# A change to a kernel

A Trainium2 kernel in raw Bass. Each change is traced through the code before it is run; then its result is given, and at the end why.

## The inputs

From the reference program:

~~~python
kernel_name = 'mk_macaron_d1_jaxref_r4_77af8a'
~~~

The reference program's inputs, by name, type and shape:

~~~text
L0_attn_hidden_states: float32 [8, 512, 256]
L0_attn_Wq: float32 [256, 256]
L0_attn_bq: float32 [256]
L0_attn_Wk: float32 [256, 256]
L0_attn_bk: float32 [256]
L0_attn_Wv: float32 [256, 256]
L0_attn_bv: float32 [256]
L0_attn_Wo: float32 [256, 256]
L0_attn_bo: float32 [256]
L0_attn_pos_bias: float32 [16, 128, 128]
L0_ffn_macro_w: float32 [256, 4]
L0_ffn_micro_w: float32 [4, 256, 2]
L0_ffn_gate_w: float32 [8, 256, 512]
L0_ffn_up_w: float32 [8, 256, 512]
L0_ffn_down_w: float32 [8, 512, 256]
~~~

## The kernel

This version passes the check below. Parts that the changes do not touch are left out, as marked.

~~~python
import concourse.bass as bass
from concourse import mybir
from contextlib import ExitStack
F32 = mybir.dt.float32
I32 = mybir.dt.int32
ALU = mybir.AluOpType
ACT = mybir.ActivationFunctionType
AX = mybir.AxisListType
P = 128
B, S, D = 8, 512, 256
T = B * S
NT = T // P
TB = S // P
DC = D // P
F = 512
FC = F // P
G, E = 4, 2
NEXP = G * E
NS = NT + G - 1
NR = G + NEXP
C_W, C_MEAN, C_RSTD, C_TOK, RW = D, D + 2, D + 3, D + 4, D + 5
CAP = T + P
SPARE = G * CAP
H, HD = 16, 16
W, STRIDE = 128, 64
NWIN = (S - W) // STRIDE + 1
HQ = 4
NQ = H // HQ
UNITS = NWIN * NQ
HS = 2 * HD
NB = 4
HC = P // HD
LN_EPS = 1e-5
TOPK_EPS = 1e-9
BIG = 3.0e38
OPEN = 1
NORM_STEPS, ROUTE_STEPS, TABLE_STEPS = 3, 21, 18
CONSTS = 6 + 2 * G + 3 + 3
NPROJ = 2 * DC + TB
ATTN_LOADS = 9
SHIFTS = NWIN - 1
def macaron_kernel(nc, x_in, Wq, bq, Wk, bk, Wv, bv, Wo, bo, pos_bias, macro_w, micro_w, gate_w, up_w, down_w, out):
    ctx = ExitStack()
    with ctx:
        def sb(name, shape, dt=F32):
            return ctx.enter_context(nc.sbuf_tensor(name, shape, dt))
        def sem(name):
            return ctx.enter_context(nc.semaphore(name))
        sorted_rows = nc.dram_tensor("sorted_rows", [SPARE + P, RW], F32, kind="Internal").ap()
        mid = nc.dram_tensor("mid", [T + (G + 1) * P, D], F32, kind="Internal").ap()
        wgu = sb("wgu", [P, 2 * DC * NEXP * F])
        wd = sb("wd", [P, FC, NEXP, D])
        wg = wgu[:, 0:DC * NEXP * F].rearrange("p (c e f) -> p c e f", c=DC, e=NEXP)
        wu = wgu[:, DC * NEXP * F:].rearrange("p (c e f) -> p c e f", c=DC, e=NEXP)
        big = sb("big", [P, NS * RW])
        tiles = big[:, :].rearrange("p (t r) -> p t r", r=RW)
        tiles_i = big[:, :].bitcast(I32).rearrange("p (t r) -> p t r", r=RW)
        km = big[:, 0:H * S].rearrange("p (h s) -> p h s", h=H)
        ident = sb("ident", [P, P])
        tri = sb("tri", [P, P])
        ones = sb("ones", [P, P])
# ... lines 62 to 98 left out
        tile_group = sb("tile_group", [P, NS], I32)
        tile_start = sb("tile_start", [P, NS], I32)
        xn = sb("xn", [P, D])
        xt = sb("xt", [P, DC, P])
        sl = sb("sl", [P, E, F])
        hb = sb("hb", [P, E, F])
        ht = sb("ht", [P, E, F])
        yt = sb("yt", [P, D])
        yidx = sb("yidx", [P, 1], I32)
        at = [0]
        def part(*shape):
            n = 1
            for k in shape:
                n *= k
            v = wgu[:, at[0]:at[0] + n]
            at[0] += n
            names = "abcd"[:len(shape)]
            if len(shape) > 1:
# ... lines 117 to 140 left out
        bank = [ctx.enter_context(nc.psum_tensor(f"bank{i}", [P, 512], F32)) for i in range(8)]
        const_made, spare_written = sem("const_made"), sem("spare_written")
        x_loaded = [sem("x_loaded0"), sem("x_loaded1")]
        wr_loaded, w_loaded, w_reloaded = sem("wr_loaded"), sem("w_loaded"), sem("w_reloaded")
# ... lines 145 to 148 left out
        scattered = [sem("scattered0"), sem("scattered1")]
        totals_done, table_step, tables_ready, pads_scattered = (sem("totals_done"), sem("table_step"),
                                                                 sem("tables_ready"), sem("pads_scattered"))
        xs_loaded, xn_ready, xt_psum, xt_ready = sem("xs_loaded"), sem("xn_ready"), sem("xt_psum"), sem("xt_ready")
        gu_done, silu_done, h_ready = sem("gu_done"), sem("silu_done"), sem("h_ready")
        ht_psum, ht0_ready, ht1_ready = sem("ht_psum"), sem("ht0_ready"), sem("ht1_ready")
        d_done, y_ready, y_scattered, y_free = sem("d_done"), sem("y_ready"), sem("y_scattered"), sem("y_free")
        aw_loaded, apads_made, nbias_ready, qb_ready, icount_made = (
            sem("aw_loaded"), sem("apads_made"), sem("nbias_ready"), sem("qb_ready"), sem("icount_made"))
# ... lines 158 to 164 left out
        ctx_zero, acc_done, o_done, res_ready = sem("ctx_zero"), sem("acc_done"), sem("o_done"), sem("res_ready")
        batch_open, unit_open, scatter_open = sem("batch_open"), sem("unit_open"), sem("scatter_open")
        def prep_use(b):
            return b * 2 + (B - 1) if type(b) is not int else (B if b == 0 else B + 2 * b - 1)
        def route_use(b):
            return b * 2 + (B + 2) if type(b) is not int or b < B - 1 else 3 * B - 1
        def flat(v):
            return v.rearrange("p a d -> p (a d)")
        def steps(u):
            return SIDE.get(u, ())
        SIDE = {0: ("stats_route",), 1: ("norm_route",), 3: ("turn_route",), 4: ("copy_route",), 6: ("logits",),
                7: ("stats_prep",), 8: ("choose",), 9: ("norm_prep",), 10: ("rank",), 12: ("place",), 15: ("turn_prep",), 16: ("copy_prep",), 18: ("k0",), 19: ("k0_copy",),
                20: ("k1",), 21: ("k1_copy",)}
        block = ctx.enter_context(nc.Block())
        @block.sync
        def _(sp):
            sp.sem_inc(km_loaded, OPEN)
            def load_x(r, par):
                sp.dma_start(stage[:, par, :, 0:D], x_in[bass.ds(r, 1)].rearrange("a (t p) d -> p (a t) d", p=P)
                             if type(r) is not int else x_in[r].rearrange("(t p) d -> p t d", p=P)).then_inc(x_loaded[par], 16)
            load_x(0, 0)
            load_x(1, 1)
# ... lines 187 to 196 left out
            def ffn(n):
                t0 = n * NS
                sp.wait_ge(tables_ready, n + 1)
                sp.wait_ge(spare_written, 16)
                sp.wait_ge(scattered[0], 16 * TB * (B // 2 + n * B))
                sp.wait_ge(scattered[1], 16 * TB * (B // 2))
                sp.wait_ge(pads_scattered, 16 * G * (n + 1))
                def load(j):
                    at_ = tile_start[0:1, bass.ds(j, 1)] if type(j) is not int else tile_start[0:1, j:j + 1]
                    row = sp.value_load(at_, min_val=0, max_val=SPARE)
                    dst = tiles[:, j, :] if type(j) is int else flat(tiles[:, bass.ds(j, 1), :])
                    sp.dma_start(dst, sorted_rows[bass.ds(row, P), :]).then_inc(xs_loaded, 16)
                load(0)
                with sp.Fori(1, NS) as j:
                    sp.wait_ge(xs_loaded, (j + t0) * 16)
                    load(j)
            ffn(0)
            sp.wait_ge(apads_made, 2)
            sp.dma_start(wq_s, Wq.rearrange("(c p) n -> p c n", p=P)).then_inc(aw_loaded, 16)
            sp.dma_start(wk_s, Wk.rearrange("(c p) n -> p c n", p=P)).then_inc(aw_loaded, 16)
            sp.dma_start(wv_s, Wv.rearrange("(c p) n -> p c n", p=P)).then_inc(aw_loaded, 16)
            sp.dma_start(nbias, pos_bias.rearrange("h q k -> q h k")).then_inc(aw_loaded, 16)
            sp.dma_start(bv_s, bv.partition_broadcast(P)).then_inc(aw_loaded, 16)
            sp.dma_start(qkb[:, 0, :], bq.rearrange("(c p) -> p c", p=P), allow_slow_non_contiguous=True).then_inc(aw_loaded, 16)
            sp.dma_start(qkb[:, 1, :], bk.rearrange("(c p) -> p c", p=P), allow_slow_non_contiguous=True).then_inc(aw_loaded, 16)
            sp.dma_start(wo_s, Wo.rearrange("(c p) n -> p c n", p=P)).then_inc(aw_loaded, 16)
            sp.dma_start(bo_s, bo.partition_broadcast(P)).then_inc(aw_loaded, 16)
            def rows_of(b):
                if type(b) is int:
                    return mid[b * S:(b + 1) * S, :].rearrange("(t p) d -> p t d", p=P)
                return mid[bass.ds(b * S, S), :].rearrange("(t p) d -> p t d", p=P)
            def load_batch(b):
                sp.dma_start(xb, rows_of(b)).then_inc(xb_loaded, 16)
# ... lines 230 to 239 left out
            def batch(b, last):
                if not last:
                    sp.wait_ge(xa_ready, (prep_use(b) + 1) * TB)
                    load_batch(b + 1)
                sp.wait_ge(scattered[0], b * (16 * TB) + 16 * TB * (B // 2))
                sp.dma_start(stage[:, 0, :, 0:D], rows_of(b)).then_inc(res_loaded, 16)
                if not last:
                    sp.wait_ge(s_done, b * UNITS + UNITS + OPEN)
                    mask_keys(b + 1)
                    shift_values(b + 1)
# ... lines 250 to 255 left out
                batch(b, False)
            batch(B - 1, True)
            sp.wait_ge(res_ready, B * TB + OPEN)
            for e in range(NEXP):
                sp.dma_start(wg[:, :, e, :], gate_w[e].rearrange("(c p) f -> p c f", p=P)).then_inc(w_reloaded, 16)
                sp.dma_start(wu[:, :, e, :], up_w[e].rearrange("(c p) f -> p c f", p=P)).then_inc(w_reloaded, 16)
            ffn(1)
            sp.wait_ge(y_scattered, 16 * NS * 2)
        @block.gpsimd
        def _(pool):
# ... lines 266 to 281 left out
            def power(k, src, dst):
                pool.wait_ge(var_ready, k + 1)
                pool.tensor_tensor(dst, src, mhalf[:], ALU.pow).then_inc(rstd_ready, 1)
            def scatter(r, k, par):
                pool.wait_ge(rstd_ready, k + 1)
                pool.wait_ge(pos_ready, r + 1)
                pool.sem_inc(scatter_open, 1)
                for t in range(TB):
                    pool.indirect_dma_start(sorted_rows, bass.IndirectOffsetOnAxis(ap=pos[:, par, t:t + 1], axis=0),
                                            stage[:, par, t, :], None).then_inc(scattered[par], 16)
            def scatter_pads(n):
                pool.wait_ge(tables_ready, n + 1)
                for g in range(G):
                    pool.indirect_dma_start(sorted_rows, bass.IndirectOffsetOnAxis(ap=pad_pos[:, g:g + 1], axis=0),
                                            pads[:, g, :], None).then_inc(pads_scattered, 16)
            def ffn(n, dst):
                def put(j):
                    pool.wait_ge(y_ready, j + (n * NS + 1) + OPEN)
                    pool.sem_inc(scatter_open, 1)
                    pool.indirect_dma_start(dst, bass.IndirectOffsetOnAxis(ap=yidx[:, 0:1], axis=0),
                                            yt[:], None).then_inc(y_scattered, 16)
                    pool.wait_ge(y_scattered, (j + (n * NS + 1)) * 16)
                    pool.sem_inc(y_free, 1)
                with pool.Fori(0, NS) as j:
                    put(j)
# ... lines 307 to 315 left out
            scatter(B - 1, B - 1, 1)
            scatter_pads(0)
            ffn(0, mid)
            pool.memset(va[:], 0.0).then_inc(apads_made, 1)
            pool.memset(km[:], 0.0).then_inc(apads_made, 1)
            last_block = S // STRIDE - 1
            over = [(1 if k in (0, last_block) else 2) + (1 if k >= last_block - 1 else 0) for k in range(last_block + 1)]
            for n in range(NWIN):
                for half in range(2):
                    pool.wait_ge(*((icount_made, 2 * n + half) if n or half else (apads_made, 2)))
                    pool.memset(inv_count[half * STRIDE:(half + 1) * STRIDE, n:n + 1],
                                (2.0 if n == NWIN - 1 else 1.0) / over[n + half]).then_inc(icount_made, 1)
# ... lines 328 to 330 left out
            def batch(b, first_, last):
                def accumulate(n):
                    pool.wait_ge(ct_ready, b * NWIN + (n + 1))
                    pool.wait_ge(acc_done if n else ctx_zero, b * NWIN + n if n else b + 1)
                    win = ctxt[:, :, n * STRIDE:n * STRIDE + W]
                    pool.tensor_tensor(win, win, ct[:, n % 2], ALU.add).then_inc(acc_done, 1)
                pool.wait_ge(o_done, b * TB + OPEN)
                pool.sem_inc(batch_open, 1)
                pool.memset(ctxt[:], 0.0).then_inc(ctx_zero, 1)
                if not first_:
                    power(route_use(b - 1), ln_t[:, 5, :], stage[:, 0, :, C_RSTD])
                accumulate(0)
                if not last:
                    power(prep_use(b + 1), ln_t[:, 5, :], ln_t[:, 4, :])
                accumulate(1)
                if not first_:
                    scatter(b + (B - 1), route_use(b - 1), 0)
                for n in range(2, NWIN):
                    accumulate(n)
                    if n == NWIN - 3:
                        pool.wait_ge(res_loaded, (b + 1) * 16)
                        pool.tensor_tensor(stage[:, 0, :, 0:D], stage[:, 0, :, 0:D],
                                           bo_s.unsqueeze(1).to_broadcast([P, TB, D]), ALU.add).then_inc(res_biased, 1)
# ... lines 354 to 360 left out
            ffn(1, out)
        @block.scalar
        def _(act):
            act.sem_inc(ht0_ready, OPEN)
            for e in range(NEXP):
                act.dma_start(wg[:, :, e, :], gate_w[e].rearrange("(c p) f -> p c f", p=P)).then_inc(w_loaded, 16)
                act.dma_start(wu[:, :, e, :], up_w[e].rearrange("(c p) f -> p c f", p=P)).then_inc(w_loaded, 16)
                act.dma_start(wd[:, :, e, :], down_w[e].rearrange("(c p) n -> p c n", p=P)).then_inc(w_loaded, 16)
            def copy_xnt(k):
                act.wait_ge(xnt_psum, k * DC + (1 + OPEN))
                nc.scalar.copy(xnt[:, 0, :], bank[6][:]).then_inc(xnt0_ready, 1)
            def exp_logits(r, lg):
                act.wait_ge(logits_done, r + 1)
                nc.scalar.activation(ex[:], lg[:, 0:TB * NR].rearrange("p (t r) -> p t r", r=NR),
                                     ACT.Exp, scale=-1.0).then_inc(ex_ready, 1)
            def ffn(n):
                t0 = n * NS
                def silu(j, e, first_=False):
                    act.wait_ge(gu_done, j * E + (t0 * E + e + 1))
                    if not first_:
                        act.wait_ge(h_ready, j * E + (t0 * E + e - 1))
                    nc.scalar.activation(sl[:, e], bank[2 * e][:], ACT.Silu).then_inc(silu_done, 1)
                def copy_xt(j):
                    act.wait_ge(xt_psum, j + (t0 + 1) + OPEN)
                    nc.scalar.copy(xt[:], bank[7][:, 0:D].rearrange("p (c t) -> p c t", c=DC)).then_inc(xt_ready, 1)
                def copy_ht(j):
                    act.wait_ge(ht_psum, j * E + (t0 * E + 1))
                    nc.scalar.copy(ht[:, 0], bank[4][:]).then_inc(ht0_ready, 1)
                nc.scalar.preload_act_table(ACT.Silu)
                copy_xt(0)
                silu(0, 0, True)
                silu(0, 1, True)
                copy_xt(1)
                copy_ht(0)
                with act.Fori(1, NS - 1) as j:
                    silu(j, 0)
                    silu(j, 1)
                    copy_xt(j + 1)
                    copy_ht(j)
                silu(NS - 1, 0)
                silu(NS - 1, 1)
                copy_ht(NS - 1)
            nc.scalar.preload_act_table(ACT.Exp)
            copy_xnt(0)
            with act.Fori(0, B - 1) as r:
                exp_logits(r, bank[2])
                copy_xnt(r + 1)
            exp_logits(B - 1, bank[2])
            ffn(0)
            nc.scalar.preload_act_table(ACT.Exp)
            act.wait_ge(aw_loaded, 16 * ATTN_LOADS)
            nc.scalar.mul(qkb[:, 2, :], qkb[:, 0, :], -1.0 / HD ** 0.5).then_inc(qb_ready, 1)
            act.wait_ge(qb_ready, 1)
            def copy_q(b):
                for m in range(DC):
# ... lines 416 to 423 left out
            def batch(b, first_, last):
                for u in range(UNITS):
                    n, q = divmod(u, NQ)
                    act.wait_ge(sb_ready, b * UNITS + (u + 1))
                    if u >= NB:
                        act.wait_ge(pt_psum, b * UNITS + (u - NB + 1))
                    for h in range(HQ):
                        a = nc.scalar.activation(prob[:, u % NB, h], sbias[:, u % NB, h], ACT.Exp,
                                                 bias=nmax[:, u % NB, h:h + 1], scale=-1.0,
                                                 accum_out=rsum[:, n % 2, q * HQ + h:q * HQ + h + 1])
                    a.then_inc(p_ready, 1)
                    if q == 1 and n:
                        copy_values(b, n - 1)
                    for s in steps(u):
                        if s == "copy_route" and not first_:
                            copy_xnt(route_use(b - 1))
                        if s == "logits" and not first_:
                            exp_logits(b + (B - 1), bank[6])
                        if s == "copy_prep" and not last:
                            copy_xnt(prep_use(b + 1))
                copy_values(b, NWIN - 1)
                if not last:
                    copy_q(b + 1)
# ... lines 447 to 456 left out
        def _(pe):
            for s in (xnt_psum, xt_psum, s_done, o_done):
                pe.sem_inc(s, OPEN)
            def transpose(dst, src):
                return nc.tensor.transpose(dst, src, ident[:])
            def turn_batch(k):
                pe.wait_ge(xa_ready, k * TB + TB)
                for c in range(DC):
                    for t in range(TB):
                        tr = transpose(bank[6 + c][:, t * P:(t + 1) * P], xa[:, t, c * P:(c + 1) * P])
                    tr.then_inc(xnt_psum, 1)
            def logits(r, k, lg):
                pe.wait_ge(xnt0_ready, k + 1)
                pe.wait_ge(xnt1_ready, k + 1)
                for t in range(TB):
                    for c in range(DC):
                        mm = nc.tensor.matmul(lg[:, t * NR:(t + 1) * NR], xnt[:, c, t * P:(t + 1) * P], wr[:, c, :],
                                              start=(c == 0), stop=(c == DC - 1))
                mm.then_inc(logits_done, 1)
            def rank(r, rk):
                pe.wait_ge(oh_ready, r + 1)
                nc.tensor.matmul(rk[:, 0:TB * G], tri[:], oh[:].rearrange("p t g -> p (t g)"), start=True, stop=False)
                nc.tensor.matmul(rk[:, 0:TB * G], ones[:], seen[:, 0:TB].rearrange("p t g -> p (t g)"),
                                 start=False, stop=True).then_inc(rank_done, 1)
            def ffn(n, tot):
                t0 = n * NS
                nc.tensor.matmul(tot[:, 0:G], ones[:], seen[:, TB], start=True, stop=True).then_inc(totals_done, 1)
                def tx(j):
                    pe.wait_ge(xn_ready, j + (t0 + 1))
                    pe.wait_ge(xt_ready, j + t0)
                    for c in range(DC):
                        tr = transpose(bank[7][:, c * P:(c + 1) * P], xn[:, c * P:(c + 1) * P])
                    tr.then_inc(xt_psum, 1)
                def gate_up(j, g, e, first_=False):
                    pe.wait_ge(xt_ready, j + (t0 + 1))
                    if not first_:
                        pe.wait_ge(h_ready, j * E + (t0 * E + e - 1))
                    for bk_, w in ((bank[2 * e], wg), (bank[2 * e + 1], wu)):
                        for c in range(DC):
                            mm = nc.tensor.matmul(bk_[:], xt[:, c, :], flat(w[:, c, bass.ds(g * E + e, 1), :]),
                                                  start=(c == 0), stop=(c == DC - 1))
                    mm.then_inc(gu_done, 1)
                def th(j, e):
                    pe.wait_ge(h_ready, j * E + (t0 * E + e + 1))
                    pe.wait_ge((ht0_ready, ht1_ready)[e], j + t0 + OPEN)
                    for f in range(FC):
                        tr = transpose(bank[4 + e][:, f * P:(f + 1) * P], hb[:, e, f * P:(f + 1) * P])
                    tr.then_inc(ht_psum, 1)
                def down(j, g, e):
                    pe.wait_ge((ht0_ready, ht1_ready)[e], j + (t0 + 1) + OPEN)
                    if e == 0:
                        pe.wait_ge(y_ready, j + t0 + OPEN)
                    for f in range(FC):
                        mm = nc.tensor.matmul(bank[6][:, 0:D], ht[:, e, f * P:(f + 1) * P],
                                              flat(wd[:, f, bass.ds(g * E + e, 1), :]),
                                              start=(e == 0 and f == 0), stop=(e == E - 1 and f == FC - 1))
                    if e == E - 1:
                        mm.then_inc(d_done, 1)
                def group(j):
                    at_ = tile_group[0:1, j:j + 1] if type(j) is int else tile_group[0:1, bass.ds(j, 1)]
                    return pe.value_load(at_, min_val=0, max_val=G - 1)
                pe.wait_ge(tables_ready, n + 1)
                pe.wait_ge(w_loaded, 16 * 3 * NEXP)
                if n:
                    pe.wait_ge(w_reloaded, 16 * 2 * NEXP)
                tx(0)
                g0 = group(0)
                gate_up(0, g0, 0, first_=True)
# ... lines 525 to 548 left out
            pe.wait_ge(const_made, CONSTS)
            pe.wait_ge(wr_loaded, 16 * (1 + G))
            turn_batch(0)
            with pe.Fori(0, B - 1) as r:
                logits(r, r, bank[2])
                turn_batch(r + 1)
                rank(r, bank[3])
# ... lines 556 to 681 left out
            ffn(1, bank[6])
        @block.vector
        def _(dve):
            for s in (ht1_ready, y_ready, res_ready):
                dve.sem_inc(s, OPEN)
            class Chain:
                def __init__(self, name, start):
                    self.name, self.start, self.n = name, start, 0
                def __call__(self, ins):
                    self.n += 1
                    ins.then_inc(self.name, 1)
                    dve.wait_ge(self.name, self.start + self.n)
            def bc(v, axis, shape):
                return v.unsqueeze(axis).to_broadcast(shape)
# ... lines 696 to 715 left out
            def copy_xnt(k):
                dve.wait_ge(xnt_psum, k * DC + DC + OPEN)
                nc.vector.tensor_copy(xnt[:, 1, :], bank[7][:]).then_inc(xnt1_ready, 1)
            def stats_route(k, par, tile0):
                st = stage[:, par]
                tok = token_no[:, bass.ds(tile0, TB)] if type(tile0) is not int else token_no[:, tile0:tile0 + TB]
                nc.vector.tensor_copy(stage_i[:, par, :, C_TOK], tok)
                norm_stats(k, st, st[:, :, C_MEAN])
            def norm_route(k, par):
                st = stage[:, par]
                normalise(k, st, st[:, :, C_MEAN], st[:, :, C_RSTD])
            def choose(r, par):
                step = Chain(route_step, r * ROUTE_STEPS)
                dve.wait_ge(ex_ready, r + 1)
                step(nc.vector.tensor_scalar(ex[:], ex[:], 1.0, None, ALU.add))
                step(nc.vector.reciprocal(sg[:], ex[:]))
                step(nc.vector.tensor_reduce(best[:], sg[:, :, 0:G], AX.X, ALU.max))
                step(nc.vector.tensor_tensor(eq[:], sg[:, :, 0:G], bc(best[:], 2, [P, TB, G]), ALU.is_ge))
                step(nc.vector.tensor_tensor(eqw[:], eq[:], bc(gweight[:], 1, [P, TB, G]), ALU.mult))
                step(nc.vector.tensor_reduce(first[:], eqw[:], AX.X, ALU.max))
                nc.vector.tensor_tensor(oh[:], eqw[:], bc(first[:], 2, [P, TB, G]), ALU.is_equal)
                step(nc.vector.tensor_copy(seen[:, 0], seen[:, TB]))
                for t in range(TB):
                    i = nc.vector.tensor_tensor(seen[:, t + 1], seen[:, t], oh[:, t], ALU.add)
                    if t < TB - 1:
                        step(i)
                i.then_inc(oh_ready, 1)
                step(nc.vector.tensor_tensor(picked[:], sg[:, :, G:].rearrange("p t (g e) -> p t g e", g=G),
                                             bc(oh[:], 3, [P, TB, G, E]), ALU.mult))
                step(nc.vector.tensor_reduce(u01[:], picked[:].rearrange("p t g e -> p t e g"), AX.X, ALU.add))
                s, d, den, rc = (rs4[:, n, :] for n in range(4))
                nc.vector.tensor_scalar(d, best[:], TOPK_EPS, None, ALU.add)
                step(nc.vector.tensor_tensor(s, u01[:, :, 0], u01[:, :, 1], ALU.add))
                step(nc.vector.scalar_tensor_tensor(out=den, in0=s, scalar=TOPK_EPS, in1=d, op0=ALU.add, op1=ALU.mult))
                step(nc.vector.reciprocal(rc, den))
                step(nc.vector.tensor_tensor(s, best[:], rc, ALU.mult))
                step(nc.vector.tensor_tensor(stage[:, par, :, C_W:C_W + E], u01[:], bc(s, 2, [P, TB, E]), ALU.mult))
                return step
            def find_place(r, par, rk, step):
                dve.wait_ge(rank_done, r + 1)
                step(nc.vector.tensor_tensor(place[:], rk[:, 0:TB * G].rearrange("p (t g) -> p t g", g=G),
                                             bc(gcap[:], 1, [P, TB, G]), ALU.add))
                step(nc.vector.tensor_tensor(place[:], place[:], oh[:], ALU.mult))
                step(nc.vector.tensor_reduce(posf[:], place[:], AX.X, ALU.add))
                assert step.n == ROUTE_STEPS - 1, step.n
                step(nc.vector.tensor_copy(pos[:, par], posf[:]))
                dve.sem_inc(pos_ready, 1)
# ... lines 763 to 794 left out
            def ffn(n):
                t0 = n * NS
                def of_tile(v, j, lo, hi):
                    if type(j) is int:
                        return v[:, j, lo:hi]
                    return flat(v[:, bass.ds(j, 1), lo:hi])
                def norm_tile(j):
                    dve.wait_ge(xs_loaded, (j + (t0 + 1)) * 16)
                    dve.wait_ge(xt_psum, j + t0 + OPEN)
                    nc.vector.tensor_scalar(xn[:], of_tile(tiles, j, 0, D), of_tile(tiles, j, C_MEAN, C_MEAN + 1),
                                            of_tile(tiles, j, C_RSTD, C_RSTD + 1), ALU.subtract, ALU.mult).then_inc(xn_ready, 1)
                def product(j, e, first_=False):
                    dve.wait_ge(silu_done, j * E + (t0 * E + e + 1))
                    if not first_:
                        dve.wait_ge(ht_psum, j * E + (t0 * E + e - 1))
                    nc.vector.scalar_tensor_tensor(out=hb[:, e], in0=bank[2 * e + 1][:], scalar=of_tile(tiles, j, C_W + e, C_W + e + 1),
                                                   in1=sl[:, e], op0=ALU.mult, op1=ALU.mult).then_inc(h_ready, 1)
                def copy_ht(j):
                    dve.wait_ge(ht_psum, j * E + (t0 * E + 2))
                    nc.vector.tensor_copy(ht[:, 1], bank[5][:]).then_inc(ht1_ready, 1)
                def finish(j):
                    dve.wait_ge(d_done, j + (t0 + 1))
                    dve.wait_ge(y_free, j + t0 + OPEN)
                    nc.vector.tensor_copy(yidx[:], of_tile(tiles_i, j, C_TOK, C_TOK + 1))
                    nc.vector.scalar_tensor_tensor(out=yt[:], in0=bank[6][:, 0:D], scalar=0.5, in1=of_tile(tiles, j, 0, D),
                                                   op0=ALU.mult, op1=ALU.add).then_inc(y_ready, 1)
                norm_tile(0)
                norm_tile(1)
                product(0, 0, first_=True)
                product(0, 1, first_=True)
                with dve.Fori(1, NS - 1) as j:
                    copy_ht(j - 1)
                    product(j, 0)
                    norm_tile(j + 1)
                    product(j, 1)
                    finish(j - 1)
                j = NS - 1
                copy_ht(j - 1)
                product(j, 0)
                product(j, 1)
                finish(j - 1)
                copy_ht(j)
                finish(j)
            dve.wait_ge(const_made, CONSTS)
            dve.wait_ge(x_loaded[0], 16)
            stats_route(0, 0, 0)
            norm_route(0, 0)
            copy_xnt(0)
            def route_two(i, last):
                for par in range(2):
                    r = i * 2 + par
                    if not (last and par):
                        dve.wait_ge(x_loaded[1 - par], (i + (1 + par)) * 16)
                        stats_route(r + 1, 1 - par, (r + 1) * TB)
                        norm_route(r + 1, 1 - par)
                    step = choose(r, par)
                    if not (last and par):
                        copy_xnt(r + 1)
                    find_place(r, par, bank[3], step)
            with dve.Fori(0, B // 2 - 1) as i:
                route_two(i, False)
            route_two(B // 2 - 1, True)
            tables(0, bank[2])
            ffn(0)
            dve.wait_ge(xb_loaded, 16)
# ... lines 860 to 872 left out
                def pairs(v):
                    return v.rearrange("p (a e i) -> p a e i", e=2, i=HD)
# ... lines 875 to 966 left out
_INS = ['L0_attn_hidden_states', 'L0_attn_Wq', 'L0_attn_bq', 'L0_attn_Wk', 'L0_attn_bk', 'L0_attn_Wv', 'L0_attn_bv',
        'L0_attn_Wo', 'L0_attn_bo', 'L0_attn_pos_bias', 'L0_ffn_macro_w', 'L0_ffn_micro_w', 'L0_ffn_gate_w',
        'L0_ffn_up_w', 'L0_ffn_down_w']
def kernel(**inputs):
# ... lines 971 to 976 left out
    for name in _INS:
        a = _np.ascontiguousarray(inputs[name])
        arrays[f"in_{name}"] = a
        args.append(nc.dram_tensor(f"in_{name}", a.shape, _mybir.dt.from_np(a.dtype), kind="ExternalInput").ap())
    args.append(nc.dram_tensor("out_0", (T + (G + 1) * P, D), F32, kind="ExternalOutput").ap())
# ... lines 982 to 985 left out
~~~

## The check

Each version is built for the chip and then run in the instruction-level simulator with its race detector on. The run must end, and the outputs must be finite and agree with the reference within bounds. A version can fail by a data race, a semaphore race, a deadlock, NaN or inf, wrong values, a read of memory that it has not written, or a refusal by the build. The simulator fills memory that was never written with NaN and refuses most reads of bytes that still belong to an earlier tile. The race detector takes semaphore waits and drains, with what follows from them, as order. Queue order serves between TensorE's matmuls and transposes, except in the row-tile case below; on another engine it does not order a compute instruction's write after an earlier compute instruction's read, whatever the distance. It also counts as data races, when nothing orders them, two engines on one PSUM bank and 32-partition quadrant, reads included; two matmuls from different row tiles of one tiling mode into one bank and quadrant; and two Pool instructions in which different Q7 cores both read or both write the same 16 partitions, the cores being counted from each operand's start partition. A wait on an engine's compute instruction covers its earlier compute instructions. Most reads of SBUF or PSUM bytes last written under another tensor's name are refused, padding included.

## Change 1, to the kernel above

~~~diff
--- before.py
+++ after.py
@@ -3,6 +3,7 @@
 from contextlib import ExitStack
 F32 = mybir.dt.float32
 I32 = mybir.dt.int32
+F16 = mybir.dt.float16
 ALU = mybir.AluOpType
 ACT = mybir.ActivationFunctionType
 AX = mybir.AxisListType
@@ -33,6 +34,16 @@
 LN_EPS = 1e-5
 TOPK_EPS = 1e-9
 BIG = 3.0e38
+CH = DC * F
+NGU = 2 * NEXP
+NMAT = NGU + NEXP
+AHEAD = 2
+X_SCALE = 2.0 ** 11
+W_SCALE = 2.0 ** 14
+H_SCALE = 2.0 ** 15 / (X_SCALE * W_SCALE * (2 * D) ** 2)
+WMIN = 1e-12
+EXPONENT = 0x7F800000
+SCALE_STEPS = 7
 OPEN = 1
 NORM_STEPS, ROUTE_STEPS, TABLE_STEPS = 3, 21, 18
 CONSTS = 6 + 2 * G + 3 + 3
@@ -47,11 +58,16 @@
         def sem(name):
             return ctx.enter_context(nc.semaphore(name))
         sorted_rows = nc.dram_tensor("sorted_rows", [SPARE + P, RW], F32, kind="Internal").ap()
+        saved = nc.dram_tensor("saved", [NGU, P, 2 * CH], F16, kind="Internal").ap()
         mid = nc.dram_tensor("mid", [T + (G + 1) * P, D], F32, kind="Internal").ap()
-        wgu = sb("wgu", [P, 2 * DC * NEXP * F])
-        wd = sb("wd", [P, FC, NEXP, D])
-        wg = wgu[:, 0:DC * NEXP * F].rearrange("p (c e f) -> p c e f", c=DC, e=NEXP)
-        wu = wgu[:, DC * NEXP * F:].rearrange("p (c e f) -> p c e f", c=DC, e=NEXP)
+        w_all = sb("w_all", [P, (NMAT + AHEAD) * CH])
+        w16 = w_all[:, :].bitcast(F16)
+        gu16 = w16[:, 0:NGU * 2 * CH].rearrange("p (e w h c f) -> p e w h c f", e=NEXP, w=2, h=2, c=DC)
+        d16 = w16[:, NGU * 2 * CH:NMAT * 2 * CH].rearrange("p (e h c n) -> p e h c n", e=NEXP, h=2, c=FC)
+        def w32(k):
+            return w_all[:, (k + AHEAD) * CH:(k + AHEAD + 1) * CH]
+        def w_part(k, h):
+            return w16[:, (2 * k + h) * CH:(2 * k + h + 1) * CH]
         big = sb("big", [P, NS * RW])
         tiles = big[:, :].rearrange("p (t r) -> p t r", r=RW)
         tiles_i = big[:, :].bitcast(I32).rearrange("p (t r) -> p t r", r=RW)
@@ -99,10 +115,18 @@
         tile_group = sb("tile_group", [P, NS], I32)
         tile_start = sb("tile_start", [P, NS], I32)
         xn = sb("xn", [P, D])
-        xt = sb("xt", [P, DC, P])
+        xt = sb("xt", [P, 2, DC, P], F16)
         sl = sb("sl", [P, E, F])
         hb = sb("hb", [P, E, F])
-        ht = sb("ht", [P, E, F])
+        ht = sb("ht", [P, E, 2, F], F16)
+        ew = sb("ew", [P, E])
+        wmax = sb("wmax", [P, NMAT])
+        wm = sb("wm", [P, 3])
+        wmt = sb("wmt", [3, 4])
+        w_pow = sb("w_pow", [P, 3])
+        w_inv = sb("w_inv", [P, 3])
+        w_scale = sb("w_scale", [P, 3])
+        back = sb("back", [P, 3])
         yt = sb("yt", [P, D])
         yidx = sb("yidx", [P, 1], I32)
         at = [0]
@@ -110,7 +134,7 @@
             n = 1
             for k in shape:
                 n *= k
-            v = wgu[:, at[0]:at[0] + n]
+            v = w_all[:, at[0]:at[0] + n]
             at[0] += n
             names = "abcd"[:len(shape)]
             if len(shape) > 1:
@@ -149,9 +173,14 @@
         scattered = [sem("scattered0"), sem("scattered1")]
         totals_done, table_step, tables_ready, pads_scattered = (sem("totals_done"), sem("table_step"),
                                                                  sem("tables_ready"), sem("pads_scattered"))
-        xs_loaded, xn_ready, xt_psum, xt_ready = sem("xs_loaded"), sem("xn_ready"), sem("xt_psum"), sem("xt_ready")
+        xs_loaded, xn_ready, xt_psum = sem("xs_loaded"), sem("xn_ready"), sem("xt_psum")
+        xt_high, xt_ready, ew_ready = sem("xt_high"), sem("xt_ready"), sem("ew_ready")
+        wmax_found, wmax_turned, wmax_diag, wmax_spread = (sem("wmax_found"), sem("wmax_turned"), sem("wmax_diag"),
+                                                           sem("wmax_spread"))
+        scale_step, scales_ready, w_high, w_low, w_saved = (sem("scale_step"), sem("scales_ready"), sem("w_high"),
+                                                            sem("w_low"), sem("w_saved"))
         gu_done, silu_done, h_ready = sem("gu_done"), sem("silu_done"), sem("h_ready")
-        ht_psum, ht0_ready, ht1_ready = sem("ht_psum"), sem("ht0_ready"), sem("ht1_ready")
+        ht_psum, ht_high, ht_ready = sem("ht_psum"), sem("ht_high"), sem("ht_ready")
         d_done, y_ready, y_scattered, y_free = sem("d_done"), sem("y_ready"), sem("y_scattered"), sem("y_free")
         aw_loaded, apads_made, nbias_ready, qb_ready, icount_made = (
             sem("aw_loaded"), sem("apads_made"), sem("nbias_ready"), sem("qb_ready"), sem("icount_made"))
@@ -175,6 +204,12 @@
         SIDE = {0: ("stats_route",), 1: ("norm_route",), 3: ("turn_route",), 4: ("copy_route",), 6: ("logits",),
                 7: ("stats_prep",), 8: ("choose",), 9: ("norm_prep",), 10: ("rank",), 12: ("place",), 15: ("turn_prep",), 16: ("copy_prep",), 18: ("k0",), 19: ("k0_copy",),
                 20: ("k1",), 21: ("k1_copy",)}
+        def which(k):
+            return 2 if k >= NGU else k % 2
+        def beside(r):
+            per = NMAT // (B // 4) if r < B // 2 else NMAT // (B // 2)
+            k = (r - B // 4 if r < B // 2 else r - B // 2) * per
+            return range(k, k + per)
         block = ctx.enter_context(nc.Block())
         @block.sync
         def _(sp):
@@ -206,12 +241,22 @@
                     row = sp.value_load(at_, min_val=0, max_val=SPARE)
                     dst = tiles[:, j, :] if type(j) is int else flat(tiles[:, bass.ds(j, 1), :])
                     sp.dma_start(dst, sorted_rows[bass.ds(row, P), :]).then_inc(xs_loaded, 16)
-                load(0)
-                with sp.Fori(1, NS) as j:
+                def load_after(j):
                     sp.wait_ge(xs_loaded, (j + t0) * 16)
                     load(j)
+                load(0)
+                if n == 0:
+                    sp.wait_ge(w_low, NMAT)
+                    with sp.Fori(1, NGU + 1) as j:
+                        load_after(j)
+                        k = j - 1
+                        sp.dma_start(saved[bass.ds(k, 1)].rearrange("a p n -> p (a n)"),
+                                     w16[:, bass.ds(k * (2 * CH), 2 * CH)]).then_inc(w_saved, 16)
+                with sp.Fori(1 if n else NGU + 1, NS) as j:
+                    load_after(j)
             ffn(0)
             sp.wait_ge(apads_made, 2)
+            sp.wait_ge(w_saved, 16 * NGU)
             sp.dma_start(wq_s, Wq.rearrange("(c p) n -> p c n", p=P)).then_inc(aw_loaded, 16)
             sp.dma_start(wk_s, Wk.rearrange("(c p) n -> p c n", p=P)).then_inc(aw_loaded, 16)
             sp.dma_start(wv_s, Wv.rearrange("(c p) n -> p c n", p=P)).then_inc(aw_loaded, 16)
@@ -256,9 +301,10 @@
                 batch(b, False)
             batch(B - 1, True)
             sp.wait_ge(res_ready, B * TB + OPEN)
-            for e in range(NEXP):
-                sp.dma_start(wg[:, :, e, :], gate_w[e].rearrange("(c p) f -> p c f", p=P)).then_inc(w_reloaded, 16)
-                sp.dma_start(wu[:, :, e, :], up_w[e].rearrange("(c p) f -> p c f", p=P)).then_inc(w_reloaded, 16)
+            per = NGU // G
+            for g in range(G):
+                sp.dma_start(w16[:, g * per * 2 * CH:(g + 1) * per * 2 * CH].rearrange("p (k n) -> p k n", k=per),
+                             saved[g * per:(g + 1) * per].rearrange("k p n -> p k n")).then_inc(w_reloaded, 16)
             ffn(1)
             sp.wait_ge(y_scattered, 16 * NS * 2)
         @block.gpsimd
@@ -316,6 +362,7 @@
             scatter(B - 1, B - 1, 1)
             scatter_pads(0)
             ffn(0, mid)
+            pool.wait_ge(w_saved, 16 * NGU)
             pool.memset(va[:], 0.0).then_inc(apads_made, 1)
             pool.memset(km[:], 0.0).then_inc(apads_made, 1)
             last_block = S // STRIDE - 1
@@ -361,11 +408,15 @@
             ffn(1, out)
         @block.scalar
         def _(act):
-            act.sem_inc(ht0_ready, OPEN)
             for e in range(NEXP):
-                act.dma_start(wg[:, :, e, :], gate_w[e].rearrange("(c p) f -> p c f", p=P)).then_inc(w_loaded, 16)
-                act.dma_start(wu[:, :, e, :], up_w[e].rearrange("(c p) f -> p c f", p=P)).then_inc(w_loaded, 16)
-                act.dma_start(wd[:, :, e, :], down_w[e].rearrange("(c p) n -> p c n", p=P)).then_inc(w_loaded, 16)
+                for k, w, chunks in ((2 * e, gate_w, DC), (2 * e + 1, up_w, DC), (NGU + e, down_w, FC)):
+                    act.dma_start(w32(k).rearrange("p (c n) -> p c n", c=chunks),
+                                  w[e].rearrange("(c p) n -> p c n", p=P)).then_inc(w_loaded, 16)
+            def high(k):
+                if k >= AHEAD:
+                    act.wait_ge(w_low, k - AHEAD + 1)
+                i = which(k)
+                nc.scalar.activation(w_part(k, 0), w32(k), ACT.Copy, scale=w_scale[:, i:i + 1]).then_inc(w_high, 1)
             def copy_xnt(k):
                 act.wait_ge(xnt_psum, k * DC + (1 + OPEN))
                 nc.scalar.copy(xnt[:, 0, :], bank[6][:]).then_inc(xnt0_ready, 1)
@@ -379,33 +430,47 @@
                     act.wait_ge(gu_done, j * E + (t0 * E + e + 1))
                     if not first_:
                         act.wait_ge(h_ready, j * E + (t0 * E + e - 1))
-                    nc.scalar.activation(sl[:, e], bank[2 * e][:], ACT.Silu).then_inc(silu_done, 1)
-                def copy_xt(j):
+                    nc.scalar.activation(sl[:, e], bank[2 * e][:], ACT.Silu, scale=back[:, 0:1]).then_inc(silu_done, 1)
+                def high_xt(j):
                     act.wait_ge(xt_psum, j + (t0 + 1) + OPEN)
-                    nc.scalar.copy(xt[:], bank[7][:, 0:D].rearrange("p (c t) -> p c t", c=DC)).then_inc(xt_ready, 1)
-                def copy_ht(j):
-                    act.wait_ge(ht_psum, j * E + (t0 * E + 1))
-                    nc.scalar.copy(ht[:, 0], bank[4][:]).then_inc(ht0_ready, 1)
+                    nc.scalar.activation(xt[:, 0], bank[7][:, 0:D].rearrange("p (c t) -> p c t", c=DC), ACT.Copy,
+                                         scale=X_SCALE).then_inc(xt_high, 1)
+                def high_ht(j, e):
+                    act.wait_ge(ht_psum, j * E + (t0 * E + e + 1))
+                    nc.scalar.copy(ht[:, e, 0], bank[4 + e][:]).then_inc(ht_high, 1)
                 nc.scalar.preload_act_table(ACT.Silu)
-                copy_xt(0)
+                high_xt(0)
                 silu(0, 0, True)
+                high_xt(1)
                 silu(0, 1, True)
-                copy_xt(1)
-                copy_ht(0)
+                high_ht(0, 0)
                 with act.Fori(1, NS - 1) as j:
                     silu(j, 0)
+                    high_ht(j - 1, 1)
+                    high_xt(j + 1)
                     silu(j, 1)
-                    copy_xt(j + 1)
-                    copy_ht(j)
-                silu(NS - 1, 0)
-                silu(NS - 1, 1)
-                copy_ht(NS - 1)
+                    high_ht(j, 0)
+                j = NS - 1
+                silu(j, 0)
+                high_ht(j - 1, 1)
+                silu(j, 1)
+                high_ht(j, 0)
+                high_ht(j, 1)
             nc.scalar.preload_act_table(ACT.Exp)
             copy_xnt(0)
-            with act.Fori(0, B - 1) as r:
+            with act.Fori(0, B // 2) as r:
                 exp_logits(r, bank[2])
                 copy_xnt(r + 1)
-            exp_logits(B - 1, bank[2])
+            act.wait_ge(scales_ready, 1)
+            for r in range(B // 2, B):
+                todo = list(beside(r))
+                for k in todo[:len(todo) // 3]:
+                    high(k)
+                exp_logits(r, bank[2])
+                if r < B - 1:
+                    copy_xnt(r + 1)
+                for k in todo[len(todo) // 3:]:
+                    high(k)
             ffn(0)
             nc.scalar.preload_act_table(ACT.Exp)
             act.wait_ge(aw_loaded, 16 * ATTN_LOADS)
@@ -487,38 +552,41 @@
                     for c in range(DC):
                         tr = transpose(bank[7][:, c * P:(c + 1) * P], xn[:, c * P:(c + 1) * P])
                     tr.then_inc(xt_psum, 1)
+                def parts(chunks):
+                    return [(hl, hr, c) for hl, hr in ((0, 0), (0, 1), (1, 0)) for c in range(chunks)]
                 def gate_up(j, g, e, first_=False):
                     pe.wait_ge(xt_ready, j + (t0 + 1))
                     if not first_:
                         pe.wait_ge(h_ready, j * E + (t0 * E + e - 1))
-                    for bk_, w in ((bank[2 * e], wg), (bank[2 * e + 1], wu)):
-                        for c in range(DC):
-                            mm = nc.tensor.matmul(bk_[:], xt[:, c, :], flat(w[:, c, bass.ds(g * E + e, 1), :]),
-                                                  start=(c == 0), stop=(c == DC - 1))
+                    for w in range(2):
+                        for i, (hx, hw, c) in enumerate(parts(DC)):
+                            mm = nc.tensor.matmul(bank[2 * e + w][:], xt[:, hx, c, :],
+                                                  flat(gu16[:, bass.ds(g * E + e, 1), w, hw, c, :]),
+                                                  start=(i == 0), stop=(i == 3 * DC - 1))
                     mm.then_inc(gu_done, 1)
                 def th(j, e):
                     pe.wait_ge(h_ready, j * E + (t0 * E + e + 1))
-                    pe.wait_ge((ht0_ready, ht1_ready)[e], j + t0 + OPEN)
+                    pe.wait_ge(ht_ready, j * E + (t0 * E + e - 1) + OPEN)
                     for f in range(FC):
                         tr = transpose(bank[4 + e][:, f * P:(f + 1) * P], hb[:, e, f * P:(f + 1) * P])
                     tr.then_inc(ht_psum, 1)
                 def down(j, g, e):
-                    pe.wait_ge((ht0_ready, ht1_ready)[e], j + (t0 + 1) + OPEN)
+                    pe.wait_ge(ht_ready, j * E + (t0 * E + e + 1) + OPEN)
                     if e == 0:
                         pe.wait_ge(y_ready, j + t0 + OPEN)
-                    for f in range(FC):
-                        mm = nc.tensor.matmul(bank[6][:, 0:D], ht[:, e, f * P:(f + 1) * P],
-                                              flat(wd[:, f, bass.ds(g * E + e, 1), :]),
-                                              start=(e == 0 and f == 0), stop=(e == E - 1 and f == FC - 1))
+                    for i, (hh, hw, f) in enumerate(parts(FC)):
+                        mm = nc.tensor.matmul(bank[6][:, 0:D], ht[:, e, hh, f * P:(f + 1) * P],
+                                              flat(d16[:, bass.ds(g * E + e, 1), hw, f, :]),
+                                              start=(e == 0 and i == 0), stop=(e == E - 1 and i == 3 * FC - 1))
                     if e == E - 1:
                         mm.then_inc(d_done, 1)
                 def group(j):
                     at_ = tile_group[0:1, j:j + 1] if type(j) is int else tile_group[0:1, bass.ds(j, 1)]
                     return pe.value_load(at_, min_val=0, max_val=G - 1)
                 pe.wait_ge(tables_ready, n + 1)
-                pe.wait_ge(w_loaded, 16 * 3 * NEXP)
+                pe.wait_ge(w_low, NMAT)
                 if n:
-                    pe.wait_ge(w_reloaded, 16 * 2 * NEXP)
+                    pe.wait_ge(w_reloaded, 16 * G)
                 tx(0)
                 g0 = group(0)
                 gate_up(0, g0, 0, first_=True)
@@ -549,7 +617,15 @@
             pe.wait_ge(const_made, CONSTS)
             pe.wait_ge(wr_loaded, 16 * (1 + G))
             turn_batch(0)
-            with pe.Fori(0, B - 1) as r:
+            with pe.Fori(0, B // 2) as r:
+                logits(r, r, bank[2])
+                turn_batch(r + 1)
+                rank(r, bank[3])
+            pe.wait_ge(wmax_found, 1)
+            nc.tensor.transpose(bank[4][0:3, 0:P], wm[:], ident[:]).then_inc(wmax_turned, 1)
+            pe.wait_ge(wmax_diag, 1)
+            nc.tensor.matmul(bank[5][:, 0:3], ones[0:3, :], wmt[:, 1:4], start=True, stop=True).then_inc(wmax_spread, 1)
+            with pe.Fori(B // 2, B - 1) as r:
                 logits(r, r, bank[2])
                 turn_batch(r + 1)
                 rank(r, bank[3])
@@ -682,7 +758,7 @@
             ffn(1, bank[6])
         @block.vector
         def _(dve):
-            for s in (ht1_ready, y_ready, res_ready):
+            for s in (ht_ready, y_ready, res_ready):
                 dve.sem_inc(s, OPEN)
             class Chain:
                 def __init__(self, name, start):
@@ -807,42 +883,92 @@
                     dve.wait_ge(silu_done, j * E + (t0 * E + e + 1))
                     if not first_:
                         dve.wait_ge(ht_psum, j * E + (t0 * E + e - 1))
-                    nc.vector.scalar_tensor_tensor(out=hb[:, e], in0=bank[2 * e + 1][:], scalar=of_tile(tiles, j, C_W + e, C_W + e + 1),
+                    if e == 0:
+                        dve.wait_ge(ew_ready, j + (t0 + 1))
+                    nc.vector.scalar_tensor_tensor(out=hb[:, e], in0=bank[2 * e + 1][:], scalar=ew[:, e:e + 1],
                                                    in1=sl[:, e], op0=ALU.mult, op1=ALU.mult).then_inc(h_ready, 1)
-                def copy_ht(j):
-                    dve.wait_ge(ht_psum, j * E + (t0 * E + 2))
-                    nc.vector.tensor_copy(ht[:, 1], bank[5][:]).then_inc(ht1_ready, 1)
+                def expert_weights(j, first_=False):
+                    if not first_:
+                        dve.wait_ge(h_ready, j * E + t0 * E)
+                    nc.vector.tensor_scalar(ew[:], of_tile(tiles, j, C_W, C_W + E), back[:, 1:2], None,
+                                            ALU.mult).then_inc(ew_ready, 1)
+                def low_xt(j):
+                    dve.wait_ge(xt_high, j + (t0 + 1))
+                    nc.vector.scalar_tensor_tensor(out=xt[:, 1], in0=bank[7][:, 0:D].rearrange("p (c t) -> p c t", c=DC),
+                                                   scalar=X_SCALE, in1=xt[:, 0], op0=ALU.mult,
+                                                   op1=ALU.subtract).then_inc(xt_ready, 1)
+                def low_ht(j, e):
+                    dve.wait_ge(ht_high, j * E + (t0 * E + e + 1))
+                    nc.vector.tensor_tensor(ht[:, e, 1], bank[4 + e][:], ht[:, e, 0], ALU.subtract).then_inc(ht_ready, 1)
                 def finish(j):
                     dve.wait_ge(d_done, j + (t0 + 1))
                     dve.wait_ge(y_free, j + t0 + OPEN)
                     nc.vector.tensor_copy(yidx[:], of_tile(tiles_i, j, C_TOK, C_TOK + 1))
-                    nc.vector.scalar_tensor_tensor(out=yt[:], in0=bank[6][:, 0:D], scalar=0.5, in1=of_tile(tiles, j, 0, D),
+                    nc.vector.scalar_tensor_tensor(out=yt[:], in0=bank[6][:, 0:D], scalar=back[:, 2:3], in1=of_tile(tiles, j, 0, D),
                                                    op0=ALU.mult, op1=ALU.add).then_inc(y_ready, 1)
                 norm_tile(0)
+                expert_weights(0, first_=True)
+                low_xt(0)
                 norm_tile(1)
                 product(0, 0, first_=True)
+                low_xt(1)
                 product(0, 1, first_=True)
+                low_ht(0, 0)
+                expert_weights(1)
                 with dve.Fori(1, NS - 1) as j:
-                    copy_ht(j - 1)
                     product(j, 0)
+                    low_ht(j - 1, 1)
                     norm_tile(j + 1)
+                    low_xt(j + 1)
                     product(j, 1)
+                    low_ht(j, 0)
+                    expert_weights(j + 1)
                     finish(j - 1)
                 j = NS - 1
-                copy_ht(j - 1)
                 product(j, 0)
+                low_ht(j - 1, 1)
                 product(j, 1)
+                low_ht(j, 0)
                 finish(j - 1)
-                copy_ht(j)
+                low_ht(j, 1)
                 finish(j)
             dve.wait_ge(const_made, CONSTS)
             dve.wait_ge(x_loaded[0], 16)
             stats_route(0, 0, 0)
             norm_route(0, 0)
             copy_xnt(0)
-            def route_two(i, last):
+            def largest(k):
+                nc.vector.tensor_reduce(wmax[:, k:k + 1], w32(k), AX.X, ALU.max, apply_absolute_value=True)
+            def scales():
+                step = Chain(scale_step, 0)
+                nc.vector.tensor_reduce(wm[:, 0:2], wmax[:, 0:NGU].rearrange("p (e w) -> p w e", w=2), AX.X, ALU.max)
+                nc.vector.tensor_reduce(wm[:, 2:3], wmax[:, NGU:NMAT], AX.X, ALU.max).then_inc(wmax_found, 1)
+                dve.wait_ge(wmax_turned, 1)
+                step(nc.vector.tensor_reduce(wmt[:, 0:1], bank[4][0:3, 0:P], AX.X, ALU.max))
+                nc.vector.tensor_scalar(wmt[:, 1:4], ident[0:3, 0:3], wmt[:, 0:1], None, ALU.mult).then_inc(wmax_diag, 1)
+                dve.wait_ge(wmax_spread, 1)
+                step(nc.vector.tensor_scalar(wm[:], bank[5][:, 0:3], WMIN, None, ALU.max))
+                step(nc.vector.tensor_single_scalar(w_pow[:].bitcast(I32), wm[:].bitcast(I32), EXPONENT, ALU.bitwise_and))
+                step(nc.vector.reciprocal(w_inv[:], w_pow[:]))
+                nc.vector.tensor_scalar(w_scale[:], w_inv[:], W_SCALE, None, ALU.mult)
+                nc.vector.tensor_scalar(back[:, 0:1], w_pow[:, 0:1], 1.0 / (X_SCALE * W_SCALE), None, ALU.mult)
+                step(nc.vector.tensor_scalar(back[:, 1:2], w_inv[:, 0:1], H_SCALE, None, ALU.mult))
+                step(nc.vector.tensor_scalar(back[:, 2:3], w_pow[:, 0:1], w_pow[:, 1:2],
+                                             0.5 / (X_SCALE * W_SCALE * H_SCALE * W_SCALE), ALU.mult, ALU.mult))
+                step(nc.vector.tensor_tensor(back[:, 2:3], back[:, 2:3], w_pow[:, 2:3], ALU.mult))
+                assert step.n == SCALE_STEPS, step.n
+                dve.sem_inc(scales_ready, 1)
+            def low(k):
+                dve.wait_ge(w_high, k + 1)
+                i = which(k)
+                nc.vector.scalar_tensor_tensor(out=w_part(k, 1), in0=w32(k), scalar=w_scale[:, i:i + 1],
+                                               in1=w_part(k, 0), op0=ALU.mult, op1=ALU.subtract).then_inc(w_low, 1)
+            def route_two(i, last, between=None, ready=None):
                 for par in range(2):
                     r = i * 2 + par
+                    todo = list(beside(r)) if between else []
+                    for k in todo[:len(todo) // 3]:
+                        between(k)
                     if not (last and par):
                         dve.wait_ge(x_loaded[1 - par], (i + (1 + par)) * 16)
                         stats_route(r + 1, 1 - par, (r + 1) * TB)
@@ -850,10 +976,15 @@
                     step = choose(r, par)
                     if not (last and par):
                         copy_xnt(r + 1)
+                    for k in todo[len(todo) // 3:]:
+                        between(k)
                     find_place(r, par, bank[3], step)
-            with dve.Fori(0, B // 2 - 1) as i:
-                route_two(i, False)
-            route_two(B // 2 - 1, True)
+            route_two(0, False)
+            dve.wait_ge(w_loaded, 16 * NMAT)
+            route_two(1, False, largest)
+            scales()
+            for i in range(B // 4, B // 2):
+                route_two(i, i == B // 2 - 1, low)
             tables(0, bank[2])
             ffn(0)
             dve.wait_ge(xb_loaded, 16)
~~~

### Trace

1. Hunks in order.
- Constants: F16, CH=1024, NGU=16, NMAT=24, AHEAD=2, scales, SCALE_STEPS=7.
- Buffers: `wgu` and `wd` become `w_all` with fp16 views. DRAM `saved` is new, `xt` and `ht` become fp16 pairs, and small `ew`, `wmax`, `wm`, `wmt`, `w_pow`, `w_inv`, `w_scale`, `back` are added. `part` now carves `w_all`.
- Semaphores: `ht0_ready`/`ht1_ready` become `ht_high`/`ht_ready`. Added are `xt_high`, `ew_ready`, four `wmax_*`, `scale_step`, `scales_ready`, `w_high`, `w_low`, `w_saved`.
- SP: saves 16 blocks in ffn(0), waits `w_saved`, reloads with 4 DMAs.
- Pool: one wait on `w_saved`.
- ACT: 24 loads to `w32(k)`, `high(k)`, `high_xt`, `high_ht`, a new loop order.
- PE: three-term matmuls, new waits, a transpose into bank 4 and a matmul into bank 5.
- DVE: `largest`, `scales`, `low`, `low_xt`, `low_ht`, `expert_weights`; the route loop is partly unrolled.

2. Layout. `w32(k)` holds bytes (k+2)*4096 to (k+3)*4096; `w_part(k,h)` starts at (2k+h)*2048. Matrix k in fp16 therefore covers the old `w32(k-2)`. The last, `w32(23)`, ends at 26*4096, the end of `w_all`. `gu16` indexes e, w, h, c, f, so k=2e+w; `d16` begins at 16*4096 with 8*2*4*256 elements. Both agree with the load list `(2 * e, ...), (2 * e + 1, ...), (NGU + e, ...)`. `part` had 16384 floats in `wgu`; now fp16 `d16` starts at exactly float 16384, so down weights survive attention if the views stay in the old bound, which the passing code's slices had to. `w_all` costs 106,496 bytes against 98,304 before, `xt` and `ht` are unchanged. The total cannot be formed.

3. Does the in-place split overwrite something unread? `high(k)` waits `w_low >= k-1`, so `low(k-2)` is complete; that one waited for `high(k-2)`. k=2: waits 1, writes slot 2, which was `w32(0)`. k=23: waits 22. `low(k)` waits `w_high >= k+1`, and through `high(k)` it is behind `low(k-2)`, so even the same-engine write after read is ordered. k=0 and 1 write slots no load touched. The chain closes on `act.wait_ge(w_low, k - AHEAD + 1)`.

4. Coverage. `beside(2)` is 0..11, `beside(3)` 12..23; r=4..7 give six each from 0, 6, 12, 18. ACT and DVE use the same order. `w_loaded` is awaited at 384 = 24*16 before `largest`. For r=4, ACT does high 0, 1, exp_logits(4), copy_xnt(5), high 2..5; DVE does low 0, 1, stats and norm 5, choose(4), copy_xnt(5), low 2..5, find_place(4). exp_logits(4) needs logits(4), whose copies of batch 4 are already made; copy_xnt(5) needs norm 5, before choose on DVE. For r=7, low 20..23 follow choose(7) and high 20..23 follow exp_logits(7). No cycle appears.

5. Is `wmax` read stale by `scales`? `largest(23)` has no increment, but find_place(3) follows with several `step` waits, and a wait on an engine's later compute instruction covers its earlier compute instructions. `wmax_found` rides on the second reduce into `wm`. PE reaches `pe.wait_ge(wmax_found, 1)` after rank(3), which DVE needed before. Transpose: [128,3] to bank 4 partitions 0..2. `wmt[:, 0:1]` is stepped before use as scalar, the diagonal is multiplied with `ones[0:3, :]` giving each maximum on 128 partitions. Banks 4 and 5 are otherwise idle in routing by the printed lines. Rewriting `wm` waits `wmax_spread`, after PE's read.

6. Step count: wmt, wm, and, reciprocal, back 1, back 2, product = 7. `w_scale` and `back[:,0:1]` carry no step, but the later step covers them before `scales_ready`. 0x7F800000 is exact in fp32 and as a raw pattern, so the mask leaves the power of two either way.

7. Can fp16 overflow? |w|/pow < 2, times 2^14, under 2^15. A normalised x is at most about 16, times 2^11, gives 32768. For h: |u| and |silu(g)| are at most 16*16*2*pow = 512*pow, and `H_SCALE` divides by 512^2 with 2^15, so at most 32768. All lie below 65504. `back[:,0]` undoes gate's factor before Silu. hb = true h * XS*WS*HS/(pow_g*pow_u), and `back[:,2]` is 0.5*pow_g*pow_u*pow_d/(XS*WS*HS*WS). The algebra matches; the omitted low*low term is near 2^-22.

8. ffn semaphores. `ht_ready` increments run (0,0), then (j-1,1),(j,0), ending (33,1),(34,0),(34,1); `ht_high` on ACT has the same order. `th(j,e)` needs 2j+e-1, the copy of (j-1,e); `down` needs 2j+e+1. th(0,0) waits 0, as `pe.wait_ge(xt_ready, j + t0)` already does at tx(0). Banks 4, 5 and 7: ACT reads, DVE waits `ht_high`/`xt_high`, PE waits DVE's increment. So no two engines meet on a bank.

9. `ew`: expert_weights(j+1) waits `h_ready` 2(j+1), after product(j,1); product(j,0) waits `ew_ready` j+1. expert_weights(0) of ffn(1) is separated by attention's waits, and norm_tile(0) has awaited the row load. This holds.

10. `high_xt(j+1)` now stands before `silu(j,1)`, losing the old wait on gate_up(j,1). Can it overwrite `xt[:, 0]` while gate_up(j,1) reads? It waits for tx(j+1); if PE issues gate_up(j,1) before tx(j+1), in-order completion of matmuls covers it. Likewise `low_ht(j-1,1)` now follows product(j,0), which needs gate_up(j,0) ahead of down(j-1,1) on PE. The PE loop order is in left-out lines of `ffn`; no printed line contradicts either order.

11. ACT and DVE in a middle trip, j=5: silu(5,0), high_ht(4,1), high_xt(6), silu(5,1), high_ht(5,0) against product(5,0), low_ht(4,1), norm_tile(6), low_xt(6), product(5,1), low_ht(5,0), expert_weights(6), finish(4). high_xt(6) needs norm_tile(6), which depends only on product(5,0) and low_ht(4,1), both served earlier on ACT. The printed part has no cycle.

12. Save and reload. SP waits `w_low` 24, then j=1..16 save k=0..15; loads continue at 17..34, so each tile is loaded once. `w_saved` 256 is awaited by SP and Pool before either writes views. Other writers come behind `aw_loaded` or `xb_loaded`. The reload follows `res_ready` as before; 4 DMAs give 64 = `16 * G`. All are fp16 to fp16, so no cast on SP. Merging a size-1 `a` with an unequal stride occurs already in `of_tile`.

13. Operands. Matmuls have both inputs fp16 and fp32 PSUM; transposes stay fp32. `low_ht` and `low_xt` have one PSUM tensor input; `low` has two SBUF inputs from partition 0. Reductions write fp32. ACT Copy takes a per-partition scale pointer, which the Trainium skill's page on ScalarE activation tables permits for scale generally.

14. Weighing: no fault follows from printed lines. The riskiest new access is ACT's write of `xt[:, 0]` ahead of `silu(j,1)`; `act.wait_ge(xt_psum, j + (t0 + 1) + OPEN)` closes it given PE order. SBUF space and unseen PE order remain the doubts. The forecast is a pass.

Verdict before the run: it passes the check (chance of passing: 80 in 100).

### Result

The version passed the check.

## Why change 1 passed

A near version failed with a data race:

~~~text
RaceCondition: Single-core race (core 0)
WRITE(ew) without proper synchronization with prior op READ(ew) which is DVE instruction #423, but this WRITE is only synchronized with DVE instructions through #422.
Prior Instruction I-5883 : DVE TensorScalarPtr wait:S[ew_ready]>=1 out=[dt.float32@hb_set:[[1024, 128], [1, 512]]] in=[dt.float32@bank1_set:[[512, 128], [1, 512]], dt.float32@ew_set:[[2, 128], [1, 1]], dt.float32@sl_set:[[1024, 128], [1, 512]]] op0=AluOpType.mult reverse0=False op1=AluOpType.mult reverse1=False apply_transpose=False is_tensor_scalar_addr=False is_scalar_tensor_tensor=True is_tensor_tensor_scan=False negate_second_output=False  update:S[h_ready]++1
[cut]
~~~

From that version to this one:

~~~diff
--- before.py
+++ after.py
@@ -888,5 +888,7 @@
                     nc.vector.scalar_tensor_tensor(out=hb[:, e], in0=bank[2 * e + 1][:], scalar=ew[:, e:e + 1],
                                                    in1=sl[:, e], op0=ALU.mult, op1=ALU.mult).then_inc(h_ready, 1)
-                def expert_weights(j):
+                def expert_weights(j, first_=False):
+                    if not first_:
+                        dve.wait_ge(h_ready, j * E + t0 * E)
                     nc.vector.tensor_scalar(ew[:], of_tile(tiles, j, C_W, C_W + E), back[:, 1:2], None,
                                             ALU.mult).then_inc(ew_ready, 1)
@@ -906,5 +908,5 @@
                                                    op0=ALU.mult, op1=ALU.add).then_inc(y_ready, 1)
                 norm_tile(0)
-                expert_weights(0)
+                expert_weights(0, first_=True)
                 low_xt(0)
                 norm_tile(1)
@@ -912,6 +914,6 @@
                 low_xt(1)
                 product(0, 1, first_=True)
+                low_ht(0, 0)
                 expert_weights(1)
-                low_ht(0, 0)
                 with dve.Fori(1, NS - 1) as j:
                     product(j, 0)
@@ -920,6 +922,6 @@
                     low_xt(j + 1)
                     product(j, 1)
+                    low_ht(j, 0)
                     expert_weights(j + 1)
-                    low_ht(j, 0)
                     finish(j - 1)
                 j = NS - 1
~~~

The place most easily broken is the reuse of the two-column buffer `ew`. `expert_weights(j + 1)` rewrites it while `product(j, 1)`, on the same engine, may still be reading `ew[:, 1]` as its scalar operand. The check does not take queue order on DVE as order for a write after an earlier read.

The line that keeps it right is `dve.wait_ge(h_ready, j * E + t0 * E)`. Each product increments `h_ready` once, so the call for tile j waits for 2j increments in ffn(0), through `product(j - 1, 1)`. For tile 1 that is 2, which `product(0, 1)` supplies; ffn(1) adds `t0 * E` = 70.

The near version had no such wait. Its message names the pair's read: a DVE `TensorScalarPtr` reading `ew_set` with `bank1_set` and writing `hb_set`, with `wait:S[ew_ready]>=1`, which is `product(0, 0)`. The write was synchronized only through #422, one short of #423. The message as cut does not print the write; in the near version's code the next write of `ew` after that read is `expert_weights(1)`.

The two moved `low_ht` calls also give some order. `low_ht(0, 0)` waits on `ht_high`, which follows from `th(0, 0)` and its wait on `h_ready`, so it already puts `expert_weights(1)` behind `product(0, 0)`. It does not cover `product(0, 1)`, which the `h_ready` wait does. The rule comes from the check and the message. The Trainium skill measures a same-engine read after a write as unsafe, and says nothing as direct of this write after a read.

The trace in hindsight. The forecast was right. Step 9 decided it, naming the `h_ready` wait after `product(j,1)`.

Step 13 has a false universal: "Matmuls have both inputs fp16" fails for the new matmul into bank 5, whose inputs `ones[0:3, :]` and `wmt[:, 1:4]` are fp32; nothing in the forecast hung on it. Step 1 calls the DVE route loop partly unrolled, but its `Fori` is gone and all four `route_two` calls are unrolled. Step 11 says `norm_tile(6)` depends only on two DVE calls, but it also waits on `xs_loaded` and `xt_psum`. Step 9 is loose: "expert_weights(0) of ffn(1) is separated by attention's waits" rests on left-out lines.

Steps 8, 10 and 11 rest on PE's order in the left-out part of `ffn`, and step 5's use of banks 4 and 5 on printed lines only. The pass settles those doubts for the simulator, and that SBUF space and the merged `saved` view were accepted. Behaviour on the chip: not run.

To carry over. When a change adds a small buffer that one engine both reads and rewrites each trip, check that the rewrite waits on a semaphore the last reader increments, counted for the first trip as well.
